# A change to a kernel

A Trainium2 kernel in raw Bass. Each change is traced through the code before it is run; then its result is given, and at the end why.

## The inputs

From the reference program:

~~~python
kernel_name = 'mk_seq_postln_d1_jaxref_r8_310f0e'
~~~

The reference program's inputs, by name, type and shape:

~~~text
L0_attn_x: float32 [16, 512, 128]
L0_attn_Wq: float32 [128, 128]
L0_attn_Wk: float32 [128, 128]
L0_attn_Wv: float32 [128, 128]
L0_attn_Wo: float32 [128, 128]
L0_attn_G1: float32 [128, 8]
L0_attn_G2: float32 [8, 128]
L0_attn_gamma: float32 [128]
L0_attn_beta: float32 [128]
L0_attn_theta: float32 [16, 1, 8]
L0_ffn_router_w: float32 [8, 128]
L0_ffn_rg: float32 [8, 128, 512]
L0_ffn_ru: float32 [8, 128, 512]
L0_ffn_rd: float32 [8, 512, 128]
L0_ffn_sg: float32 [128, 1024]
L0_ffn_su: float32 [128, 1024]
L0_ffn_sd: float32 [1024, 128]
~~~

## The kernel

This version passes the check below. Parts that the changes do not touch are left out, as marked.

~~~python
import concourse.bass as bass
from concourse import mybir
from contextlib import ExitStack
f32 = mybir.dt.float32
f32r = mybir.dt.float32r
bf16 = mybir.dt.bfloat16
i32 = mybir.dt.int32
u32 = mybir.dt.uint32
ALU = mybir.AluOpType
ACT = mybir.ActivationFunctionType
AX = mybir.AxisListType
P = 128
D = 128
B, S = 16, 512
NC = S // P
T = 64
NS = S // T - 1
H, HD = 16, 8
# ... lines 19 to 29 stand in the diff
EPS = 1e-5
EPS_RMS = 2.0 ** -23
# ... lines 32 to 35 left out
def build(nc, x, wqk, wvg, g1t, g2, wo, gamma, beta, theta, rwt, rg, ru, rd, sg, su, sd, out):
    x_v = x.rearrange("b (c p) d -> b p c d", p=P)
    out_v = out.rearrange("b (c p) d -> b p c d", p=P)
    ctx = ExitStack()
    with ctx:
        def sb(name, shape, dt=f32):
            return ctx.enter_context(nc.sbuf_tensor(name, shape, dt))
# ... lines 43 to 51 stand in the diff
        ones = sb("ones", [P, P], bf16)
        headmask = sb("headmask", [P, 2, 64])
# ... lines 54 to 60 left out
        empty = sb("empty", [P, CT * RW])
        zeros = sb("zeros", [P, D])
# ... lines 63 to 79 left out
        QT = sb("QT", [P, 2, 2, 2, 2 * P])
        KT = sb("KT", [P, 2, 2, S])
        QM = sb("QM", [P, 2, 2, 2, 2, 4, P])
        Kt = sb("Kt", [P, 2, NC, 256])
        VP = sb("VP", [P, 2, NC, 512])
# ... lines 85 to 87 left out
        th = sb("th", [P, 2, S])
        y2 = sb("y2", [P, NC, D])
        pos_n = y2[:].rearrange("p c d -> p (c d)")
        wv = sb("wv", [P, NC, D])
        s1 = sb("s1", [P, NC, D])
        before_f, g1t_s, g2_s = wv[:, 0], s1[0:8, 0], s1[0:8, 1]
        x1 = sb("x1", [P, 2, NC, RW])
        x1T = sb("x1T", [P, S])
        st = sb("st", [P, NC, 6])
# ... lines 97 to 111 left out
        slotv = sb("slotv", [P, NC, 8])
        pick = sb("pick", [P, 2 * NC, 8])
# ... lines 114 to 122 stand in the diff
        sf = sb("sf", [P, 2, S])
        xs = empty[:, 0:2 * S].rearrange("p (i c d) -> p i c d", i=2, c=NC)
        def flat(t):
            axes = "abcdef"[:len(t.shape) - 1]
            return t[:].rearrange(f"p {' '.join(axes)} -> p ({' '.join(axes)})")
        xg = flat(QM)[:, 0:2 * CT * RW].rearrange("p (e j d) -> p e j d", e=2, j=CT)
        ye = flat(VP)[:, 0:2 * CT * D].rearrange("p (e j d) -> p e j d", e=2, j=CT)
        wraw = flat(QT).rearrange("p (e g n) -> p e g n", e=2, g=2)
        wd = flat(KT)[:, 0:2 * FR].rearrange("p (e f d) -> p e f d", e=2, f=FR // P)
# ... lines 132 to 153 stand in the diff
        EB = [EB2[:, 0], EB2[:, 1], GB, UB]
        ld_w = sem("weights_loaded"); ld_q = sem("wqk_loaded"); ld_g = sem("wv_g1_g2_loaded"); ld_t = sem("theta_loaded"); z_vp = sem("values_cleared"); z_qm = sem("q_by_head_cleared"); ld_x = sem("x_loaded"); c_pool = sem("pool_constants"); c_id = sem("identity")
        c_dve = sem("dve_constants"); c_sin = sem("table_ready"); c_g = sem("g1g2_product"); c_warm = sem("act_table_warm")
        pe_xT = sem("x_transposed")
        pe_qk = sem("qk_projected")
        pe_vg = sem("vg_projected")
        pe_kt = sem("k_by_token")
        pe_E = sem("energies")
        pe_S = sem("state_summed")
        pe_av0 = sem("first_block_out")
        pe_av = sem("attention_out")
        pe_wo = sem("wo_projected")
        pe_x1T = sem("x1_transposed")
        pe_lg = sem("logits")
        pe_gt = sem("shared_gate")
        pe_up = sem("shared_up")
        pe_dn = sem("shared_down")
        a_x1h = sem("x1hi_ready"); v_x1l = sem("x1lo_ready"); a_sf = sem("shared_silu"); v_h = sem("shared_hidden"); v_xs = sem("shared_added")
        pe_pos = sem("positions")
        a_xhi = sem("xhi_ready"); a_silu = sem("silu_ready"); a_v = sem("v_ready"); a_th = sem("gate_ready")
        a_kt = sem("kt_ready"); a_out = sem("out_copied"); a_x1T = sem("x1T_ready"); a_tw = sem("route_tanh")
# ... lines 175 to 195 stand in the diff
                eng.wait_ge(s, value)
        def last(n):
            return min(n, B - 1)
        def within(b, lo, hi):
            return lo <= b <= hi
# ... lines 201 to 203 left out
        def shared_turn(b):
            if 2 <= b < FIRST_LATE + 2:
# ... lines 206 to 208 left out
        def no_ffn(b):
            return FIRST_LATE + 2 <= b < B
        def position_bank(b):
            if no_ffn(b):
                return GB[:, 0:8 * NC]
            return SBK[:, P:P + 8 * NC]
        def stage2(eng, step):
            for e in range(E):
                step(e, e % 2)
# ... lines 218 to 225 stand in the diff
            sp.dma_start(xin[:, 0], x_v[0]).then_inc(ld_x, 16)
            sp.dma_start(sq[:, 0], wqk).then_inc(ld_q, 16)
            sp.dma_start(theta_s[:], theta).then_inc(ld_t, 16)
            for dst, src in [(g1t_s, g1t), (g2_s, g2), (sq[:, 1, 0:D], wvg)]:
                sp.dma_start(dst, src).then_inc(ld_g, 16)
            for dst, src in [(bet[:], beta.rearrange("(o d) -> o d", o=1).broadcast_to([P, D])), (wo_s[:], wo), (rwt_s[:], rwt),
                             (gam[:], gamma.rearrange("(o d) -> o d", o=1).broadcast_to([P, D]))]:
                sp.dma_start(dst, src).then_inc(ld_w, 16)
            sp.wait_ge(ld_x, 16)
            sp.dma_start(xin[:, 1], x_v[1]).then_inc(ld_x, 16)
            sp.dma_start(sraw[0], sg).then_inc(s_ld, 16)
            sp.dma_start(sraw[1], su).then_inc(s_ld, 16)
# ... lines 238 to 244 stand in the diff
                sp.dma_start(wd[:, par], rd[e].rearrange("(f p) d -> p f d", p=P)).then_inc(e_ld, 16)
# ... lines 246 to 255 stand in the diff
                    need(sp, g_xb, b + 1)
# ... lines 257 to 267 stand in the diff
                    keep_sum(shared_turn(b - 1))
                if within(b, -1, 14):
# ... lines 270 to 273 left out
                    for g2 in (0, 1):
                        for h in range(8):
                            rows = slice(16 * h, 16 * h + 16)
                            sp.dma_start(QM[rows, 1 - par, g2, :, :, h % 4].rearrange("p t c n -> p (t c) n"),
                                         QT[rows, 1 - par, g2].rearrange("p t (c n) -> p (t c) n", c=2)).then_inc(g_qm[g2], 16)
                if b == B:
                    sp.wait_ge(pe_av, 4 * B)
                    load_weights(0, 0)
# ... lines 282 to 292 stand in the diff
            sp.wait_ge(e_ldx, 16)
            load_rows(1, 1)
            def step(e, par):
                if within(e, 0, E - 2):
                    need(sp, e_ld, 48 * (e + 1))
                    need(sp, e_w, 4 * e)
                    need(sp, e_dn, 3 * e)
                    load_weights(e + 1, 1 - par)
                if within(e, 0, E - 3):
                    need(sp, e_ldx, 16 * (e + 2))
                    need(sp, e_xT, 3 * (e + 1))
# ... lines 304 to 359 stand in the diff
            g.memset(ident[:], 0.0).then_inc(c_id, 1)
            gp.wait_ge(c_id, 1)
            g.affine_select(out=ident[:], in_=ident[:], compare_op=ALU.not_equal, fill=1.0, base=0,
                            pattern=[[-1, P]], channel_multiplier=1).then_inc(c_id, 1)
            g.memset(zeros[:], 0.0).then_inc(c_pool, 1)
# ... lines 365 to 367 left out
            gp.wait_ge(c_pool, 3)
            g.affine_select(out=bits[:], in_=bits[:], compare_op=ALU.is_ge, fill=0.0, base=0,
                            pattern=[[-16, 8]], channel_multiplier=1).then_inc(c_pool, 1)
            gp.wait_ge(c_pool, 4)
# ... lines 372 to 383 left out
            for n, rows in ((13, slice(0, T)), (14, slice(T, P))):
                gp.wait_ge(c_pool, n)
                g.affine_select(out=causal[rows], in_=causal[rows], compare_op=ALU.is_ge, fill=0.0, base=0,
                                pattern=[[1, T]], channel_multiplier=-1).then_inc(c_pool, 1)
            gp.wait_ge(c_pool, 15)
# ... lines 389 to 407 left out
            gp.wait_ge(ld_w, 4 * 16)
            def step(b, par):
# ... lines 410 to 417 left out
                if within(b, -1, 14):
                    need(gp, ld_x, 16 * (f + 1))
                    need(gp, v_ln, 8 * (f - 1))
                    g.tensor_tensor(xb[:, 1 - par], xin[:, 1 - par], bet[:].unsqueeze(1).broadcast_to([P, NC, D]),
                                    ALU.add).then_inc(g_xb, 1)
                if b == 1:
                    gp.wait_ge(s_ld, 48)
                    for i in (0, 1):
                        g.tensor_copy(ws_hi[:, i], sraw[i]).then_inc(s_w, 1)
                        gp.wait_ge(s_w, 2 * i + 1)
                        g.tensor_tensor(ws_lo[:, i], sraw[i], ws_hi[:, i].bitcast(f32), ALU.subtract).then_inc(s_w, 1)
                if b in (0, 1):
                    gp.wait_ge(c_pool, 24)
                    gp.wait_ge(g_qm[1], P * (b + 1))
                    for e in range(b * E // 2, (b + 1) * E // 2):
                        gp.dma_start(xg_r[e], empty[:]).then_inc(g_sc, 16)
                if within(b, 2, B + 1):
                    need(gp, g_sc, P * (b - 1))
# ... lines 436 to 441 stand in the diff
                                             oob_is_err=False).then_inc(g_sc, 16)
            stage1(gp, step)
            gp.wait_ge(pe_vg, 2 * B)
            def split(k, kp):
                for i in (0, 1):
                    need(gp, e_ld, 48 * (k + 1))
                    g.tensor_copy(we_hi[:, kp, i], wraw[:, kp, i]).then_inc(e_w, 1)
                    need(gp, e_w, 4 * k + 2 * i + 1)
# ... lines 450 to 490 stand in the diff
        def _(act):
            a = nc.scalar
            act.wait_ge(c_pool, 1)
            a.activation(warm[:], zeros[:, 0:1], ACT.Silu).then_inc(c_warm, 1)
            def clear(t, count):
                return a.activation(t.rearrange("p (a n) -> p a n", n=P), zeros[:].unsqueeze(1).broadcast_to([P, count // P, P]), ACT.Copy)
# ... lines 497 to 503 left out
            def copy_out(b, c, par):
                need(act, pe_av, 4 * b + c + 1)
                need(act, pe_wo, b - 1)
                a.activation(oT[:, par, P * c:P * (c + 1)], OB[:, P * c:P * (c + 1)], ACT.Copy).then_inc(a_out, 1)
            def values(f, par, i):
                need(act, pe_vg, 2 * f + i + 1)
                need(act, pe_av, 4 * (f - 1))
                for c in (0, 1):
                    src = PB[i][:, 256 * c:256 * c + D].rearrange("p (j i d) -> p j i d", j=4, i=4)
                    a.activation(vp_view(par, 2 * i + c), src, ACT.Copy).then_inc(a_v, 1)
                need(act, v_y, f - 1)
                src = PB[i][:].rearrange("p (c n) -> p c n", c=2)[:, :, D:2 * D]
                dst = th[:, par].rearrange("p (c n) -> p c n", c=NC)[:, 2 * i:2 * i + 2]
                a.activation(dst, src, ACT.Tanh, scale=0.5).then_inc(a_th, 1)
            def shared_silu(b, f, q=None):
                q = shared_turn(b) if q is None else q
                if q is not None:
                    need(act, pe_gt, 8 * q + f + 1)
                    need(act, v_h, 8 * q + f - 1)
                    a.activation(sf[:, f % 2], GB[:], ACT.Silu).then_inc(a_sf, 1)
            def step(b, par):
# ... lines 525 to 551 left out
                if b == -1:
                    clear(flat(QM)[:, 32 * P:64 * P], 32 * P).then_inc(z_qm, 1)
# ... lines 554 to 569 left out
                shared_silu(b, 5)
                if front:
                    for i in (0, 1):
                        need(act, pe_kt, 2 * f + i + 1)
                        need(act, pe_S, NS * (f - 1))
                        a.activation(Kt[:, fp, 2 * i:2 * i + 2], PB[i][:].rearrange("p (c n) -> p c n", c=2),
                                     ACT.Copy).then_inc(a_kt, 1)
                if core:
                    copy_out(b, 2, par)
                shared_silu(b, 6)
                if b == B + 1:
                    for f in TILES_B1:
# ... lines 582 to 588 stand in the diff
                        shared_silu(b, f, EARLY - 1)
            def vp_view(par, c):
                v = VP[:, par, c]
                return bass.AP(tensor=v.tensor, offset=v.offset, ap=[list(v.ap[0]), [128, 4], [40, 4], [1, 8]])
            stage1(act, step)
            def split_late(r, n):
                need(act, m_x1T, n)
                a.activation(x1T[:], PB[1][:], ACT.Copy).then_inc(m_a, 1)
                need(act, m_a, n)
                need(act, pe_up, 8 * r)
                a.activation(xhi[:, 1], x1T[:], ACT.Copy).then_inc(a_x1h, 1)
            def step(e, par):
                def split(k, kp, groups):
                    for i in groups:
                        t0, n = GROUPS[i]
                        need(act, e_xT, 3 * k + i + 1)
                        if i == 0:
                            need(act, e_gu, 12 * (k - 1))
                        a.activation(xgT_hi[:, kp, P * t0:P * (t0 + n)], PB[(3 * kp + i) % 2][:, 0:P * n],
                                     ACT.Copy).then_inc(e_hi, 1)
                def group(n):
                    for f in range(4):
                        k = 12 * e + 4 * n + f
                        need(act, e_gt, k + 1)
# ... lines 613 to 625 stand in the diff
                group(0)
                if within(e, 0, E - 2):
                    split(e + 1, 1 - par, (0, 1))
# ... lines 629 to 679 stand in the diff
            v = nc.vector
            n_c = [0]
            dve.sem_inc(v_pos, 2)
# ... lines 683 to 688 left out
            link(v.tensor_reduce(cosine[:], bits[:], AX.X, ALU.add))
            link(v.tensor_scalar(phase[:, 0:1], cosine[:], 0.25, None, ALU.mult))
# ... lines 691 to 695 left out
            v.tensor_tensor(xlo[:, 0], PB[0][:], xhi[:, 0].bitcast(f32), ALU.subtract).then_inc(v_xlo, 1)
# ... lines 697 to 713 left out
            def turn(f, fp, i):
                dst = QT[:, fp, :, i] if i < 2 else KT[:, fp, i % 2]
# ... lines 716 to 725 left out
            def mask(b, par, c, i):
                if within(b, 0, B - 1):
# ... lines 728 to 732 left out
                    if k < NS:
                        need(dve, pe_S, NS * b + k + 1)
                        need(dve, pe_av, 4 * (b - 1) + (k + 1) // 2 + 1)
                        v.tensor_tensor(SM[:, k], SBK[:, 0:128], headmask[:].rearrange("p t n -> p (t n)"),
                                        ALU.mult).then_inc(v_S, 1)
            def shared_add(par, q):
                if q is not None:
                    need(dve, pe_dn, q + 1)
                    need(dve, xs_free, q + 1)
                    v.tensor_tensor(xs[:, 1 - par], x1[:, 1 - par, :, 0:D],
                                    UB[:].rearrange("p (c d) -> p c d", c=NC), ALU.add).then_inc(v_xs, 1)
            def shared_hidden(b, f, q=None):
                q = shared_turn(b) if q is None else q
                if q is not None:
# ... lines 747 to 751 left out
                    v.tensor_tensor(hs[:, f], sf[:, f % 2], UB[:], ALU.mult).then_inc(v_h, 1)
            def moments(src, dst, n, s_bn, s_ag):
                for c in range(NC):
                    v.bn_stats(st[:, c], src[:, c]).then_inc(s_bn, 1)
                need(dve, s_bn, 4 * n + 4)
                for c in range(NC):
                    v.bn_aggr(dst[:, c], st[:, c]).then_inc(s_ag, 1)
                need(dve, s_ag, 4 * n + 4)
# ... lines 760 to 766 stand in the diff
                v.tensor_scalar(x1[:, buf, :, D], x1[:, buf, :, D], 2.0 * S, None, ALU.add).then_inc(v_tok, 1)
            def step(b, par):
                f, fp = b + 1, 1 - par
                front = within(b, -1, 14)
                back, route = within(b, 1, B), within(b, 2, B + 1)
                R = 9 * (b - 2)
                mask(b, par, 0, 0)
                if within(b, 0, 14):
                    need(dve, a_xhi, f + 1)
                    need(dve, pe_vg, 2 * f)
                    v.tensor_tensor(xlo[:, 0], PB[0][:], xhi[:, 0].bitcast(f32), ALU.subtract).then_inc(v_xlo, 1)
# ... lines 778 to 781 left out
                if q is not None:
                    need(dve, a_x1h, q + 1)
                    v.tensor_tensor(xlo[:, 1], x1T[:], xhi[:, 1].bitcast(f32), ALU.subtract).then_inc(v_x1l, 1)
# ... lines 785 to 827 left out
                if back:
# ... lines 829 to 834 left out
                    for c in range(NC):
                        v.scalar_tensor_tensor(s1[:, c], wv[:, c], rs[:, c:c + 1], xb[:, 1 - par, c], ALU.mult,
                                               ALU.add).then_inc(v_ln, 1)
# ... lines 838 to 844 left out
                if back:
                    need(dve, v_ln, 8 * b)
                    moments(s1, mv2, 2 * (b - 1) + 1, v_bn, v_ag)
                    v.tensor_scalar(vq[:, 0], mv2[:, :, 1], EPS, None, ALU.add).then_inc(v_M2, 1)
# ... lines 849 to 853 left out
                    v.tensor_tensor(vq[:, 1], vq[:, 1], mv2[:, :, 1], ALU.mult).then_inc(v_M2, 1)
                    need(dve, v_M2, 3 * (b - 1) + 3)
                    v.tensor_scalar(vq[:, 1], vq[:, 1], EPS_RMS, None, ALU.add).then_inc(v_ve, 1)
                if route:
                    need(dve, pe_pos, b - 1)
                    posb = position_bank(b).rearrange("p (c e) -> p c e", c=NC)
                    v.tensor_scalar(over[:], posb, float(CAP), FAR, ALU.is_ge, ALU.mult).then_inc(v_P, 1)
                    v.tensor_tensor(slotv[:], posb, eoff[:], ALU.add).then_inc(v_pos, 1)
                if not no_ffn(b):
                    mask(b, par, 3, 1)
                shared_hidden(b, 6)
                if route:
                    v.tensor_reduce(seen_f[:], mb[:].rearrange("p c e -> p e c"), AX.X, ALU.add).then_inc(v_P, 1)
                    need(dve, v_P, 5 * (b - 2) + 2)
                    need(dve, v_pos, b + 1)
                    v.tensor_tensor(slotv[:], slotv[:], over[:], ALU.add).then_inc(v_P, 1)
                    v.tensor_tensor(seen[:], seen[:], seen_f[:], ALU.add).then_inc(v_M, 1)
                    need(dve, v_P, 5 * (b - 2) + 3)
                    v.tensor_copy(x1[:, par, :, D + 1], ixf[:, 0]).then_inc(v_e0, 1)
                    for k in (0, 1):
                        v.tensor_tensor(pick[:, NC * k:NC * (k + 1)], oh[:, NC * k:NC * (k + 1)], slotv[:],
                                        ALU.mult).then_inc(v_M, 1)
# ... lines 876 to 886 stand in the diff
                    scale_x1(b, 1 - par)
                shared_hidden(b, 7)
                if b >= B:
                    for f in (TILES_B[1:], TILES_END)[b - B]:
                        shared_hidden(b, f, EARLY - 1)
                    if b == B + 1:
                        shared_add(par, EARLY - 1)
            stage1(dve, step)
# ... lines 895 to 908 stand in the diff
                        t0, n = GROUPS[i]
                        need(dve, e_hi, 3 * k + i + 1)
                        if i == 0:
                            need(dve, e_gu, 12 * (k - 1))
                        cols = slice(P * t0, P * (t0 + n))
                        v.tensor_tensor(xgT_lo[:, kp, cols], PB[(3 * kp + i) % 2][:, 0:P * n],
                                        xgT_hi[:, kp, cols].bitcast(f32), ALU.subtract).then_inc(e_lo, 1)
                def group(n):
                    hp = (n + par) % 2
                    for f in range(4):
                        k = 12 * e + 4 * n + f
                        w = P * GROUPS[n][1]
                        need(dve, e_silu, k + 1)
                        need(dve, e_gu, k + 1)
                        if f == 0:
# ... lines 924 to 929 stand in the diff
                if within(e, 0, E - 2):
                    split(e + 1, 1 - par, (0, 1))
# ... lines 932 to 962 stand in the diff
                    n = 8 * r + f
                    need(dve, a_sf, n + 1)
                    need(dve, pe_up, n + 1)
                    if f == 0:
                        need(dve, pe_dn, r)
                    v.tensor_tensor(hs[:, f], sf[:, f % 2], (UB[:], EB2[:, 1])[f % 2], ALU.mult).then_inc(v_h, 1)
                def split(n, r):
                    need(dve, a_x1h, r + 1)
# ... lines 971 to 1022 stand in the diff
            t = nc.tensor
            pe.wait_ge(c_id, 2)
            def three(dst, w_hi, w_lo, x_hi, x_lo):
                t.matmul(dst, w_hi, x_hi, start=True, stop=False)
                t.matmul(dst, w_hi, x_lo, start=False, stop=False)
                return t.matmul(dst, w_lo, x_hi, start=False, stop=True)
# ... lines 1029 to 1045 left out
            def step(b, par):
# ... lines 1047 to 1049 left out
                def energies(c):
# ... lines 1051 to 1055 left out
                    for t2 in (0, 1):
                        for s in (0, 1):
                            tok = slice(T * s, T * (s + 1))
                            for r in (0, 1):
                                rows = slice(64 * r, 64 * r + 64)
# ... lines 1061 to 1257 left out
            def step(e, par):
                def turn_rows(k, kp, groups):
                    need(pe, e_ldx, 16 * (k + 1))
                    for i in groups:
                        t0, n = GROUPS[i]
# ... lines 1263 to 1330 left out
def kernel(**inputs):
# ... lines 1332 to 1348 left out
    args = [nc.dram_tensor(k, v.shape, _mybir.dt.from_np(v.dtype), kind="ExternalInput").ap() for k, v in arrays.items()]
    args.append(nc.dram_tensor("out_x", (B, S, D), _mybir.dt.float32, kind="ExternalOutput").ap())
# ... lines 1351 to 1353 left out
~~~

## The check

Each version is built for the chip and then run in the instruction-level simulator with its race detector on. The run must end, and the outputs must be finite and agree with the reference within bounds. A version can fail by a data race, a semaphore race, a deadlock, NaN or inf, wrong values, a read of memory that it has not written, or a refusal by the build. The simulator fills memory that was never written with NaN and refuses most reads of bytes that still belong to an earlier tile. The race detector takes semaphore waits and drains, with what follows from them, as order. Queue order serves between TensorE's matmuls and transposes, except in the row-tile case below; on another engine it does not order a compute instruction's write after an earlier compute instruction's read, whatever the distance. It also counts as data races, when nothing orders them, two engines on one PSUM bank and 32-partition quadrant, reads included; two matmuls from different row tiles of one tiling mode into one bank and quadrant; and two Pool instructions in which different Q7 cores both read or both write the same 16 partitions, the cores being counted from each operand's start partition. A wait on an engine's compute instruction covers its earlier compute instructions. Most reads of SBUF or PSUM bytes last written under another tensor's name are refused, padding included.

## Change 1, to the kernel above

~~~diff
--- before.py
+++ after.py
@@ -19,11 +19,12 @@
 E, FR, FS = 8, 512, 1024
 CAP = int(1.25 * B * S / E)
 SLOTS = E * CAP
-RW = D + 2
+RW = D + 3
 NT = B * S
 NOWHERE = 4.0 * NT
 CT = CAP // P
 LATE = 5
+NB = 6
 FIRST_LATE = B - 1 - LATE
 EARLY = B - LATE
 GROUPS = [(0, 4), (4, 4), (8, 2)]
@@ -43,9 +44,9 @@
         def sem(name):
             return ctx.enter_context(nc.semaphore(name))
         xg_d = nc.dram_tensor("dispatched_rows", [SLOTS, RW], f32, kind="Internal").ap()
-        yd_d = nc.dram_tensor("expert_rows", [2 * NT, D], f32, kind="Internal").ap()
-        x1_d = nc.dram_tensor("x1_rows", [B, P, NC * D], f32, kind="Internal").ap()
-        weight_d = nc.dram_tensor("weights", [B, P, 2 * NC], f32, kind="Internal").ap()
+        sum_d = nc.dram_tensor("summed_rows", [NT, D], f32, kind="Internal").ap()
+        sum_b = sum_d.rearrange("(b p c) d -> b p (c d)", b=B, p=P)
+        x1_d = nc.dram_tensor("x1_rows", [LATE, P, NC * D], f32, kind="Internal").ap()
         ident = sb("ident", [P, P])
         causal = sb("causal", [P, T])
         before = sb("before", [P, P], bf16)
@@ -114,9 +115,7 @@
         slotf = sb("slotf", [P, 2 * NC])
         gap = sb("gap", [P, NC])
         gapr = sb("gapr", [P, NC])
-        tw = sb("tw", [P, NC])
         slot = sb("slot", [P, 2, 2 * NC], i32)
-        wts = sb("wts", [P, 2, 2 * NC])
         ws_hi = sb("ws_hi", [P, 2, FS], f32r)
         ws_lo = sb("ws_lo", [P, 2, FS], f32r)
         sd_s = sb("sd_s", [P, FS // P, D])
@@ -132,22 +131,16 @@
         he = sb("he", [P, 2, FR // P, S])
         sraw = [flat(he)[:, 0:FS], flat(he)[:, FS:2 * FS]]
         hs = flat(he).rearrange("p (f n) -> p f n", n=S)
-        ge = flat(QM)[:, 0:24 * P].rearrange("p (m k c d) -> p m k c d", m=3, k=2, c=NC)
-        xc = flat(QM)[:, 24 * P:36 * P].rearrange("p (m c d) -> p m c d", m=3, c=NC)
-        xo = flat(QM)[:, 36 * P:48 * P].rearrange("p (m c d) -> p m c d", m=3, c=NC)
-        x1t = flat(QM)[:, 48 * P:52 * P].rearrange("p (c d) -> p c d", c=NC)
-        y3 = [y2] + [flat(QM)[:, P * i:P * (i + 4)].rearrange("p (c d) -> p c d", c=NC) for i in (56, 60)]
-        x1a = flat(QM)[:, 52 * P:56 * P].rearrange("p (c d) -> p c d", c=NC)
+        ac = flat(QM)[:, 0:NB * NC * P].rearrange("p (i c d) -> p i c d", i=NB, c=NC)
+        x1t = flat(QM)[:, 60 * P:64 * P].rearrange("p (c d) -> p c d", c=NC)
         expert = sb("expert", [P, 1])
         second = sb("second", [P, CT])
-        goal = sb("goal", [P, CT])
+        share = sb("share", [P, 2, CT])
         goal_i = sb("goal_i", [P, 2, CT], i32)
-        w3 = [wv[:], s1[:], th[:, 0].rearrange("p (c d) -> p c d", c=NC)]
-        mv3 = sb("mv3", [P, 3, NC, 2])
-        minus_mean = sb("minus_mean", [P, 3, NC])
-        rs3 = sb("rs3", [P, 3, NC])
-        shift = sb("shift", [P, 3, NC])
-        wts3 = sb("wts3", [P, 3, 2 * NC])
+        mv3 = sb("mv3", [P, NB, NC, 2])
+        minus_mean = sb("minus_mean", [P, NB, NC])
+        rs3 = sb("rs3", [P, NB, NC])
+        shift = sb("shift", [P, NB, NC])
         EB2 = ctx.enter_context(nc.psum_tensor("energy_banks", [P, 2, 512], f32))
         banks = [ctx.enter_context(nc.psum_tensor(f"bank{i}", [P, 512], f32)) for i in range(6)]
         PB, OB, SBK, GB, UB = banks[0:2], banks[2], banks[3], banks[4], banks[5]
@@ -175,21 +168,21 @@
         v_xlo = sem("xlo_ready"); v_qk = sem("qk_turned"); v_mask = sem("energies_masked"); v_S = sem("state_masked")
         v_y = sem("gated"); v_bn = sem("stats"); v_ag = sem("moments"); v_ve = sem("variance_eps"); v_ln = sem("ln_steps")
         v_x1 = sem("x1_ready"); v_lg = sem("logits_copied"); v_rt = sem("route_steps"); v_M = sem("choices_ready")
-        v_gap = sem("gap_ready"); v_slot = sem("slots_ready"); v_pos = sem("positions_read"); v_wts = sem("weights_ready")
+        v_gap = sem("gap_ready"); v_slot = sem("slots_ready"); v_pos = sem("positions_read")
         v_e0 = sem("first_expert_noted"); v_tok = sem("tokens_noted")
         v_M2 = sem("mean_square_steps"); v_P = sem("slot_steps")
         g_xb = sem("x_beta"); g_r1 = sem("rstd1"); g_r2 = sem("rstd2")
         g_sc = sem("rows_dispatched")
         g_qm = (sem("q_by_head_first"), sem("q_by_head_second"))
-        sp_x1 = sem("sums_stored"); sp_rt = sem("route_stored"); xs_free = sem("sums_kept"); rt_free = sem("route_kept")
+        sp_x1 = sem("sums_stored"); xs_free = sem("sums_kept")
         e_ld = sem("expert_weights_loaded"); e_ldx = sem("expert_rows_loaded"); e_xT = sem("e_transposed"); e_gt = sem("e_gate"); e_gu = sem("e_up"); e_dn = sem("e_down")
         e_hi = sem("e_xhi"); e_lo = sem("e_xlo"); e_silu = sem("e_silu"); e_h = sem("e_hidden"); e_y = sem("e_copied")
         e_w = sem("e_weights_split"); s_ld = sem("shared_loaded"); s_w = sem("shared_split")
-        y_fill = sem("expert_rows_cleared"); e_ix = sem("e_goal_steps"); e_goal = sem("e_goals")
+        e_ix = sem("e_goal_steps"); e_goal = sem("e_goals")
         e_sc = (sem("e_scattered_even"), sem("e_scattered_odd"))
-        m_ld = [sem(f"m_loaded{i}") for i in range(3)]; m_st = [sem(f"m_stored{i}") for i in range(3)]
-        m_x1 = sem("m_x1_loaded"); m_x1a = sem("m_x1_to_add_loaded"); m_x1T = sem("m_x1_transposed"); m_a = sem("m_x1T_ready")
-        m_z = sem("m_sums"); m_s = sem("m_shift"); m_w1 = sem("m_weighted"); m_w = sem("m_first_sums"); sp_x1b = sem("x1_stored")
+        m_ld = [sem(f"m_loaded{i}") for i in range(NB)]; m_st = [sem(f"m_stored{i}") for i in range(NB)]
+        m_x1 = sem("m_x1_loaded"); m_x1T = sem("m_x1_transposed"); m_a = sem("m_x1T_ready")
+        m_s = sem("m_shift"); sp_x1b = sem("x1_stored")
         m_bn = sem("m_stats"); m_ag = sem("m_moments"); m_ve = sem("m_variance_eps"); m_r = sem("m_rstd"); m_o = sem("m_normed")
         def need(eng, s, value):
             if value > 0:
@@ -218,8 +211,15 @@
         def stage3(eng, group):
             for g in range(6):
                 group(g)
-        def sums_of(g):
-            return {0: (0, 1), 5: (-1, 0)}.get(g, (-1, 0, 1))
+        def late(i):
+            return B - 1 if i == LATE - 1 else FIRST_LATE + i
+        EARLY_SUMS = [m for m in range(B) if m not in [late(i) for i in range(LATE)]]
+        JOBS = [[(m, False) for m in EARLY_SUMS[0:2]]]
+        for g in range(1, LATE):
+            JOBS.append([(late(g - 1), True)] + [(m, False) for m in EARLY_SUMS[3 * g - 1:3 * g + 2]])
+        JOBS.append([(late(LATE - 1), True)])
+        FIRST_JOB = [sum(len(x) for x in JOBS[:g]) for g in range(LATE + 1)]
+        ALL_JOBS = [j for x in JOBS for j in x]
         block = ctx.enter_context(nc.Block())
         @block.sync
         def _(sp):
@@ -238,7 +238,6 @@
             sp.dma_start(sd_s[:], sd.rearrange("(f p) d -> p f d", p=P)).then_inc(s_ld, 16)
             sp.wait_ge(c_pool, 1)
             sp.sem_inc(xs_free, 2)
-            sp.sem_inc(rt_free, 2)
             def load_weights(e, par):
                 sp.dma_start(wraw[:, par, 0], rg[e]).then_inc(e_ld, 16)
                 sp.dma_start(wraw[:, par, 1], ru[e]).then_inc(e_ld, 16)
@@ -246,10 +245,7 @@
             def load_rows(e, par):
                 sp.dma_start(xg[:, par], xg_r[e]).then_inc(e_ldx, 16)
             xg_r = xg_d.rearrange("(e p j) d -> e p j d", e=E, p=P)
-            fill_r = yd_d.rearrange("(b p j) d -> b p j d", b=B, p=P)
             def step(b, par):
-                if within(b, 0, B - 1):
-                    sp.dma_start(fill_r[b], zeros[:].unsqueeze(1).broadcast_to([P, 2 * NT // (B * P), D])).then_inc(y_fill, 16)
                 if within(b, 0, 13):
                     need(sp, ld_x, 16 * (b + 2))
                     need(sp, pe_xT, b + 1)
@@ -257,11 +253,13 @@
                     sp.dma_start(xin[:, par], x_v[b + 2]).then_inc(ld_x, 16)
                 if (FIRST_LATE + 2 <= b < B or b == B + 1):
                     need(sp, v_x1, 4 * (b - 1))
-                    sp.dma_start(x1_d[b - 2].rearrange("p (c d) -> p c d", c=NC), x1[:, par, :, 0:D]).then_inc(sp_x1b, 16)
-                    need(sp, sp_x1b, 16 * min(b - 2 - FIRST_LATE + 1, LATE))
+                    n = min(b - 2 - FIRST_LATE + 1, LATE)
+                    for dst in (sum_b[b - 2], x1_d[n - 1]):
+                        sp.dma_start(dst.rearrange("p (c d) -> p c d", c=NC), x1[:, par, :, 0:D]).then_inc(sp_x1b, 16)
+                    need(sp, sp_x1b, 32 * n)
                 def keep_sum(q):
                     need(sp, v_xs, q + 1)
-                    sp.dma_start(x1_d[b - 3], xs[:, 1 - par].rearrange("p c d -> p (c d)")).then_inc(sp_x1, 16)
+                    sp.dma_start(sum_b[b - 3], xs[:, 1 - par].rearrange("p c d -> p (c d)")).then_inc(sp_x1, 16)
                     need(sp, sp_x1, 16 * (q + 1))
                     sp.sem_inc(xs_free, 1)
                 if shared_turn(b - 1) is not None:
@@ -282,11 +280,6 @@
                 if b == B + 1:
                     sp.wait_ge(g_sc, P * (B + 1))
                     load_rows(0, 0)
-                if within(b, 2, B + 1):
-                    need(sp, v_wts, b - 1)
-                    sp.dma_start(weight_d[b - 2], wts[:, par]).then_inc(sp_rt, 16)
-                    need(sp, sp_rt, 16 * (b - 1))
-                    sp.sem_inc(rt_free, 1)
                 if b == B + 1:
                     keep_sum(EARLY - 1)
             stage1(sp, step)
@@ -304,56 +297,32 @@
                     need(sp, e_goal, e + 1)
                     load_rows(e + 2, par)
             stage2(sp, step)
-            ge_r = yd_d.rearrange("(m p c) d -> m p (c d)", p=P, c=NC)
-            def load_batch(m, i):
-                if m != B - 1:
-                    sp.dma_start(xc[:, i].rearrange("p c d -> p (c d)"), x1_d[m]).then_inc(m_ld[i], 16)
-                for k in (0, 1):
-                    sp.dma_start(ge[:, i, k].rearrange("p c d -> p (c d)"), ge_r[m + k * B]).then_inc(m_ld[i], 16)
-                sp.dma_start(wts3[:, i], weight_d[m]).then_inc(m_ld[i], 16)
-            def load_x1(dst, r, s):
-                sp.dma_start(dst.rearrange("p c d -> p (c d)"), x1_d[r]).then_inc(s, 16)
+            def load_x1(n):
+                need(sp, m_x1T, n - 1)
+                sp.dma_start(x1t.rearrange("p c d -> p (c d)"), x1_d[n - 1]).then_inc(m_x1, 16)
+            def load_sums(n):
+                if n < B:
+                    need(sp, m_st[n % NB], 16 * (n // NB))
+                    sp.dma_start(ac[:, n % NB].rearrange("p c d -> p (c d)"), sum_b[ALL_JOBS[n][0]]).then_inc(m_ld[n % NB], 16)
             sp.wait_ge(e_goal, E)
             sp.wait_ge(e_xT, 3 * E)
-            load_x1(x1t, FIRST_LATE, m_x1)
-            load_x1(x1a, FIRST_LATE, m_x1a)
-            sp.wait_ge(m_x1T, 1)
-            load_x1(x1t, FIRST_LATE + 1, m_x1)
+            load_x1(1)
+            load_x1(2)
             sp.wait_ge(e_sc[0], 16 * CT * E // 2)
             sp.wait_ge(e_sc[1], 16 * CT * E // 2)
-            for i in range(3):
-                sp.sem_inc(m_st[i], 16)
-            load_batch(B - 2, 0)
-            load_batch(0, 1)
+            for n in range(NB):
+                load_sums(n)
             def group(g):
-                q = EARLY + g
-                def late(i):
-                    return B - 1 if i == LATE - 1 else FIRST_LATE + i
                 if within(g, 1, LATE - 2):
-                    need(sp, m_x1T, g + 1)
-                    load_x1(x1t, late(g + 1), m_x1)
-                for j in range(3 if within(g, 0, 4) else 2):
-                    n = 3 * g + j
-                    def load_next():
-                        if within(n, 0, B - 3):
-                            need(sp, m_z, 4 * n)
-                            load_batch(n + 1 if n < B - 3 else B - 1, (j + 2) % 3)
-                    if g < 4 or j > 0:
-                        load_next()
-                    if j == 0 and within(g, 1, 4):
-                        need(sp, v_xs, q)
-                        sp.dma_start(x1_d[late(g - 1)], xs[:, 0].rearrange("p c d -> p (c d)")).then_inc(sp_x1, 16)
-                        load_x1(x1a, late(g), m_x1a)
-                        need(sp, sp_x1, 16 * q)
-                    if g == 4 and j == 0:
-                        load_next()
-                    if within(n, 1, B):
-                        need(sp, m_o, 4 * n + 4)
-                        m = n - 2 if 1 < n < B else {1: B - 2, B: B - 1}[n]
-                        sp.dma_start(out_v[m], xo[:, (j + 2) % 3]).then_inc(m_st[(j + 2) % 3], 16)
+                    load_x1(g + 2)
+                for k, (m, is_late) in enumerate(JOBS[g]):
+                    n = FIRST_JOB[g] + k
+                    need(sp, m_o, 4 * (n + 1))
+                    sp.dma_start(out_v[m], ac[:, n % NB]).then_inc(m_st[n % NB], 16)
+                    load_sums(n + NB)
             stage3(sp, group)
-            for i, n in enumerate((6, 5, 5)):
-                sp.wait_ge(m_st[i], 16 * (n + 1))
+            for i in range(NB):
+                sp.wait_ge(m_st[i], 16 * len(range(i, B, NB)))
         @block.gpsimd
         def _(gp):
             g = nc.gpsimd
@@ -436,6 +405,7 @@
                     need(gp, v_slot, b - 1)
                     need(gp, v_e0, b - 1)
                     need(gp, v_tok, b - 1)
+                    need(gp, a_tw, b - 1)
                     for j in range(2 * NC):
                         g.indirect_dma_start(out=xg_d, out_offset=bass.IndirectOffsetOnAxis(ap=slot[:, par, j:j + 1], axis=0),
                                              in_=x1[:, par, j % NC, :], in_offset=None, bounds_check=SLOTS - 1,
@@ -450,41 +420,27 @@
                     g.tensor_tensor(we_lo[:, kp, i], wraw[:, kp, i], we_hi[:, kp, i].bitcast(f32),
                                     ALU.subtract).then_inc(e_w, 1)
             split(0, 0)
-            gp.wait_ge(y_fill, 16 * B)
+            gp.wait_ge(sp_x1, 16 * EARLY)
+            gp.wait_ge(sp_x1b, 32 * LATE)
             def step(e, par):
                 if within(e, 0, E - 2):
                     split(e + 1, 1 - par)
                 need(gp, e_goal, e + 1)
+                need(gp, e_sc[1 - par], 8 * CT * (e + par))
                 for n, (t0, cnt) in enumerate(GROUPS):
                     need(gp, e_y, 3 * e + n + 1)
                     for t in range(t0, t0 + cnt):
-                        g.indirect_dma_start(out=yd_d, out_offset=bass.IndirectOffsetOnAxis(ap=goal_i[:, par, t:t + 1], axis=0),
-                                             in_=ye[:, par, t, :], in_offset=None, bounds_check=2 * NT - 1,
-                                             oob_is_err=False).then_inc(e_sc[par], 16)
+                        g.indirect_dma_start(out=sum_d, out_offset=bass.IndirectOffsetOnAxis(ap=goal_i[:, par, t:t + 1], axis=0),
+                                             in_=ye[:, par, t, :], in_offset=None, bounds_check=NT - 1,
+                                             oob_is_err=False, compute_op=ALU.add).then_inc(e_sc[par], 16)
             stage2(gp, step)
             def group(g):
-                def first_sum(j):
-                    m, i = 3 * g + j, j % 3
-                    final = m == B - 1
-                    need(gp, m_ld[i], 64 * (g + (0 if j < 0 else 1 if j < 3 else 2)) - (16 if final else 0))
-                    need(gp, m_z, 4 * (m - 1))
-                    x_in = xs[:, 0] if final else xc[:, i]
-                    nc.gpsimd.tensor_tensor(w3[i], ge[:, i, 0], wts3[:, i, 0:NC].unsqueeze(2).broadcast_to([P, NC, D]),
-                                            ALU.mult).then_inc(m_w1, 1)
-                    need(gp, m_w1, m + 1)
-                    if final:
-                        need(gp, v_xs, B)
-                    nc.gpsimd.tensor_tensor(w3[i], w3[i], x_in, ALU.add).then_inc(m_w, 1)
-                if g == 0:
-                    first_sum(0)
-                for j in sums_of(g):
-                    m, i = 3 * g + j, j % 3
-                    if within(m, 0, B - 2):
-                        first_sum(j + 1)
-                    need(gp, m_ve, 2 * (m + 1))
-                    need(gp, m_o, 4 * (m - 1))
+                for n in range(FIRST_JOB[g], FIRST_JOB[g] + len(JOBS[g])):
+                    i = n % NB
+                    need(gp, m_ve, 2 * (n + 1))
+                    need(gp, m_o, 4 * (n - NB + 1))
                     nc.gpsimd.tensor_tensor(rs3[:, i], ve[:], minus_half[:, 0:NC], ALU.pow).then_inc(m_r, 1)
-                    need(gp, m_r, m + 1)
+                    need(gp, m_r, n + 1)
                     nc.gpsimd.tensor_tensor(shift[:, i], minus_mean[:, i], rs3[:, i], ALU.mult).then_inc(m_s, 1)
             stage3(gp, group)
         @block.scalar
@@ -582,7 +538,7 @@
                         shared_silu(b, f, EARLY - 1)
                 if within(b, 2, B + 1):
                     need(act, v_gap, b - 1)
-                    a.activation(tw[:], gapr[:], ACT.Tanh, scale=0.5).then_inc(a_tw, 1)
+                    a.activation(x1[:, par, :, D + 2], gapr[:], ACT.Tanh, scale=0.5).then_inc(a_tw, 1)
                 shared_silu(b, 7)
                 if b >= B:
                     for f in (TILES_B, TILES_END)[b - B]:
@@ -613,13 +569,6 @@
                         need(act, e_h, k - 1)
                         w = P * GROUPS[n][1]
                         a.activation(sq[:, f % 2, 0:w], EB[f % 2][:, 0:w], ACT.Silu).then_inc(e_silu, 1)
-                def rows(n):
-                    t0, cnt = GROUPS[n]
-                    need(act, e_dn, 3 * e + n + 1)
-                    if n == 0:
-                        need(act, e_sc[par], 8 * CT * (e - par))
-                    a.activation(ye[:, par, t0:t0 + cnt], (OB, SBK)[(n + par) % 2][:, 0:P * cnt].rearrange("p (t d) -> p t d", t=cnt),
-                                 ACT.Copy).then_inc(e_y, 1)
                 last_one = e == E - 1
                 if e == 0:
                     split(0, 0, (0, 1, 2))
@@ -629,51 +578,38 @@
                 group(1)
                 if within(e, 0, E - 2):
                     split(e + 1, 1 - par, (2,))
-                if last_one:
-                    rows(0)
                 group(2)
                 if last_one:
                     need(act, e_gu, 12 * E)
                     split_late(EARLY, 1)
-                else:
-                    rows(0)
-                rows(1)
-                rows(2)
             stage2(act, step)
-            act.sem_inc(m_o, 4)
             def group(g):
                 r = EARLY + g
-                def normed(j, cs=range(NC)):
-                    m = 3 * g + j
-                    need(act, m_s, m + 1)
-                    need(act, m_st[j % 3], 16 * (g + (j == 0)))
+                def normed(n, cs=range(NC)):
+                    i = n % NB
+                    need(act, m_s, n + 1)
                     for c in cs:
-                        a.activation(xo[:, j % 3, c], y3[j % 3][:, c], ACT.Identity, scale=rs3[:, j % 3, c:c + 1],
-                                     bias=shift[:, j % 3, c:c + 1]).then_inc(m_o, 1)
+                        a.activation(ac[:, i, c], ac[:, i, c], ACT.Identity, scale=rs3[:, i, c:c + 1],
+                                     bias=shift[:, i, c:c + 1]).then_inc(m_o, 1)
                 def shared_silu(f):
                     need(act, pe_gt, 8 * r + f + 1)
                     need(act, v_h, 8 * r + f - 1)
                     a.activation(sf[:, f % 2], (GB[:], EB2[:, 0])[f % 2], ACT.Silu).then_inc(a_sf, 1)
-                if g == 5:
-                    normed(-2)
-                    normed(-1)
-                    normed(0)
-                    return
-                if g == 0:
-                    for f in range(8):
-                        shared_silu(f)
-                    split_late(r + 1, 2)
-                    normed(0)
+                n = FIRST_JOB[g]
+                if g == LATE:
+                    normed(n)
                     return
                 for f in range(8):
                     shared_silu(f)
-                    if f in (1, 2):
-                        normed(-2, ((0, 1), (2, 3))[f - 1])
-                    if f in (4, 5):
-                        normed(-1, ((0, 1), (2, 3))[f - 4])
-                if within(g, 0, 3):
+                    if g > 0:
+                        normed(n - 1 + f // 4, (f % 4,))
+                if within(g, 0, LATE - 2):
                     split_late(r + 1, g + 2)
-                normed(0)
+                if g == 0:
+                    normed(n)
+                elif g < LATE - 1:
+                    normed(n + 1)
+                    normed(n + 2)
             stage3(act, group)
         @block.vector
         def _(dve):
@@ -760,7 +696,7 @@
             def scale_x1(b, buf):
                 need(dve, g_r2, b)
                 need(dve, g_sc, P * (b - 1))
-                need(dve, sp_x1b, 16 * min(b - 2 - FIRST_LATE, LATE - 1))
+                need(dve, sp_x1b, 32 * min(b - 2 - FIRST_LATE, LATE - 1))
                 for c in range(NC):
                     v.tensor_scalar(x1[:, buf, c, 0:D], s1[:, c], mv2[:, c, 0:1], rr[:, buf, 0, c:c + 1],
                                     ALU.subtract, ALU.mult).then_inc(v_x1, 1)
@@ -876,11 +812,7 @@
                     need(dve, v_M, 6 * (b - 2) + 6)
                     v.tensor_reduce(slotf[:], pick[:], AX.X, ALU.add).then_inc(v_P, 1)
                     need(dve, v_P, 5 * (b - 2) + 4)
-                    need(dve, rt_free, b - 1)
                     v.tensor_scalar(slot[:, par], slotf[:], float(SLOTS), None, ALU.min).then_inc(v_slot, 1)
-                    need(dve, a_tw, b - 1)
-                    v.tensor_scalar(wts[:, par, 0:NC], tw[:], 0.5, 0.5, ALU.mult, ALU.add).then_inc(v_P, 1)
-                    v.tensor_scalar(wts[:, par, NC:2 * NC], tw[:], -0.5, 0.5, ALU.mult, ALU.add).then_inc(v_wts, 1)
                 if b == B:
                     shared_hidden(b, TILES_B[0], EARLY - 1)
                 if back and not no_ffn(b):
@@ -895,14 +827,17 @@
             def step(e, par):
                 def goals(k, kp):
                     need(dve, e_ldx, 16 * (k + 1))
-                    v.tensor_scalar(second[:], xg[:, kp, :, D + 1], expert[:, 0:1], float(NT), ALU.not_equal,
+                    v.tensor_scalar(second[:], xg[:, kp, :, D + 1], expert[:, 0:1], 2.0, ALU.is_equal,
                                     ALU.mult).then_inc(e_ix, 1)
-                    need(dve, e_ix, 3 * k + 1)
-                    v.tensor_tensor(goal[:], second[:], xg[:, kp, :, D], ALU.add).then_inc(e_ix, 1)
+                    need(dve, e_ix, 4 * k + 1)
+                    v.scalar_tensor_tensor(second[:], second[:], 1.0, xg[:, kp, :, D + 2], ALU.subtract,
+                                           ALU.mult).then_inc(e_ix, 1)
                     v.tensor_scalar(expert[:], expert[:], 1.0, None, ALU.add).then_inc(e_ix, 1)
-                    need(dve, e_ix, 3 * k + 3)
+                    need(dve, e_ix, 4 * k + 3)
+                    v.tensor_scalar(share[:, kp], second[:], 0.5, 0.5, ALU.mult, ALU.add).then_inc(e_ix, 1)
+                    need(dve, e_ix, 4 * k + 4)
                     need(dve, e_sc[kp], 8 * CT * (k - kp))
-                    v.tensor_scalar(goal_i[:, kp], goal[:], NOWHERE, None, ALU.min).then_inc(e_goal, 1)
+                    v.tensor_scalar(goal_i[:, kp], xg[:, kp, :, D], NOWHERE, None, ALU.min).then_inc(e_goal, 1)
                 goals(e, par)
                 def split(k, kp, groups):
                     for i in groups:
@@ -924,6 +859,13 @@
                             need(dve, e_dn, 3 * e + n - 1)
                         v.tensor_tensor(he[:, hp, f, 0:w], sq[:, f % 2, 0:w], EB[2 + f % 2][:, 0:w],
                                         ALU.mult).then_inc(e_h, 1)
+                def rows(n):
+                    t0, cnt = GROUPS[n]
+                    need(dve, e_dn, 3 * e + n + 1)
+                    if n == 0:
+                        need(dve, e_sc[par], 8 * CT * (e - par))
+                    v.tensor_tensor(ye[:, par, t0:t0 + cnt], (OB, SBK)[(n + par) % 2][:, 0:P * cnt].rearrange("p (t d) -> p t d", t=cnt),
+                                    share[:, par, t0:t0 + cnt].unsqueeze(2).broadcast_to([P, cnt, D]), ALU.mult).then_inc(e_y, 1)
                 if e == 0:
                     split(0, 0, (0, 1, 2))
                 group(0)
@@ -932,31 +874,26 @@
                 group(1)
                 if within(e, 0, E - 2):
                     split(e + 1, 1 - par, (2,))
+                rows(0)
                 group(2)
+                rows(1)
+                rows(2)
             stage2(dve, step)
             def group(g):
                 r = EARLY + g
-                def weighted(j):
-                    m, i = 3 * g + j, j % 3
-                    need(dve, m_w, m + 1)
-                    need(dve, m_o, 4 * (m - 1))
+                def stats(n):
+                    need(dve, m_ld[n % NB], 16 * (n // NB + 1))
+                    need(dve, m_ag, 4 * n)
                     for c in range(NC):
-                        v.scalar_tensor_tensor(y3[i][:, c], ge[:, i, 1, c], wts3[:, i, NC + c:NC + c + 1], w3[i][:, c],
-                                               ALU.mult, ALU.add).then_inc(m_z, 1)
-                def stats(j):
-                    m = 3 * g + j
-                    need(dve, m_z, 4 * m + 4)
-                    need(dve, m_ag, 4 * m)
-                    for c in range(NC):
-                        v.bn_stats(st[:, c], y3[j % 3][:, c]).then_inc(m_bn, 1)
-                def spread(j):
-                    m = 3 * g + j
-                    i = j % 3
-                    need(dve, m_bn, 4 * m + 4)
+                        v.bn_stats(st[:, c], ac[:, n % NB, c]).then_inc(m_bn, 1)
+                def spread(n):
+                    i = n % NB
+                    need(dve, m_bn, 4 * n + 4)
+                    need(dve, m_s, n - NB + 1)
                     for c in range(NC):
                         v.bn_aggr(mv3[:, i, c], st[:, c]).then_inc(m_ag, 1)
-                    need(dve, m_ag, 4 * m + 4)
-                    need(dve, m_r, m)
+                    need(dve, m_ag, 4 * n + 4)
+                    need(dve, m_r, n)
                     v.tensor_scalar(minus_mean[:, i], mv3[:, i, :, 0], -1.0, None, ALU.mult).then_inc(m_ve, 1)
                     v.tensor_scalar(ve[:], mv3[:, i, :, 1], EPS, None, ALU.add).then_inc(m_ve, 1)
                 def hidden(f):
@@ -971,52 +908,26 @@
                     v.tensor_tensor(xlo[:, 1], x1T[:], xhi[:, 1].bitcast(f32), ALU.subtract).then_inc(v_x1l, 1)
                 def added(r, n):
                     need(dve, pe_dn, r + 1)
-                    need(dve, m_x1a, 16 * n)
-                    need(dve, sp_x1, 16 * r)
-                    v.tensor_tensor(xs[:, 0], x1a, UB[:].rearrange("p (c d) -> p c d", c=NC), ALU.add).then_inc(v_xs, 1)
+                    need(dve, m_ld[n % NB], 16 * (n // NB + 1))
+                    v.tensor_tensor(ac[:, n % NB], ac[:, n % NB], UB[:].rearrange("p (c d) -> p c d", c=NC), ALU.add).then_inc(v_xs, 1)
+                    need(dve, v_xs, r + 1)
+                n = FIRST_JOB[g]
                 if g == 0:
                     split(0, r)
-                    for f in range(8):
+                else:
+                    added(r - 1, n)
+                for f in range(8):
+                    if g < LATE:
                         hidden(f)
-                    weighted(0)
-                    split(1, r + 1)
-                    stats(0)
-                    spread(0)
-                    added(r, 1)
-                    weighted(1)
-                    stats(1)
-                    spread(1)
-                    return
-                if g == 5:
-                    weighted(-1)
-                    stats(-1)
-                    spread(-1)
-                    added(r - 1, g)
-                    weighted(0)
-                    stats(0)
-                    spread(0)
-                    return
-                hidden(0)
-                weighted(-1)
-                hidden(1)
-                stats(-1)
-                hidden(2)
-                spread(-1)
-                hidden(3)
-                weighted(0)
-                hidden(4)
-                stats(0)
-                hidden(5)
-                spread(0)
-                hidden(6)
-                hidden(7)
-                weighted(1)
-                if within(g, 0, 3):
+                    if g > 0 and f == 0:
+                        stats(n)
+                    if g > 0 and f == 1:
+                        spread(n)
+                if within(g, 0, LATE - 2):
                     split(g + 1, r + 1)
-                stats(1)
-                spread(1)
-                if within(g, 0, 3):
-                    added(r, g + 1)
+                for k in range(n + (g > 0), n + len(JOBS[g])):
+                    stats(k)
+                    spread(k)
             stage3(dve, group)
         @block.tensor
         def _(pe):
~~~

### Trace

1. Hunks in order.
 - Constants: `RW` goes from 130 to 131, `NB = 6` is new.
 - DRAM: `yd_d` and `weight_d` go; `sum_d` [8192,128] arrives; `x1_d` shrinks to 5 batches.
 - SBUF: `tw`, `wts`, `goal`, `wts3` go; `share` arrives; `ac` (QM columns 0:3072) and `x1t` (QM 7680:8192) replace `ge`, `xc`, `xo`, `x1a`, `y3`.
 - Semaphores: `v_wts`, `sp_rt`, `rt_free`, `y_fill`, `m_z`, `m_w1`, `m_w`, `m_x1a` go; `m_ld`, `m_st` become six each.
 - Job lists: `JOBS`, `FIRST_JOB`, `ALL_JOBS` replace `sums_of`.
 - SP: the fills and the weight store go; sums are stored to `sum_b`, late x1 to both `sum_b` and `x1_d`; the last stage loads and stores `ac`.
 - Pool: a wait on `a_tw` before dispatch; scatters become accumulates into `sum_d` with a wait on the other parity; the last stage keeps only pow and shift.
 - ACT: the tanh writes `x1[:, par, :, D + 2]`; `rows` leaves ACT; the norm is in place on `ac`.
 - DVE: `scale_x1` waits in 32s; the route tail loses two weight instructions and two waits; `goals` builds `share`; `rows` arrives; the last stage is rewritten.

2. Storage. `ac` takes 6*4*128 = 3072 of QM's 8192 columns, and `x1t` ends at 8192, with no overlap. `xg` takes 2*10*131 = 2620 columns under `ac`. The loads come after `sp.wait_ge(e_goal, E)` and `sp.wait_ge(e_xT, 3 * E)`, so both readers of `xg` are done. SBUF growth is under two hundred bytes a partition; the total cannot be formed.

3. Is the weight right? For a first choice, `D+1` equals `expert`, so `second` = 2, then (2-1)*tw, then share = 0.5+0.5tw. For a second choice it is (0-1)*tw, giving 0.5-0.5tw. Both match the removed `wts` formulas. The row index `D` has the layout b, p, c, as `ge_r` and now `sum_b` use it.

4. `goals` counts: four `e_ix` increments (compare, subtract-multiply, expert step, share). The waits are 4k+1, 4k+3 and 4k+4. For k=0: 1, 3, 4; for k=7: 29, 31, 32. These agree. `share[:, kp]` is rewritten two experts after its readers in `rows`; the `e_ix` waits of the expert between cover those earlier DVE reads.

5. Accumulating scatters. The Trainium skill's DMA page warns that an accumulate reads its destination and writes it later, so a concurrent write is lost, and that indices must be unique within one DMA. A token occurs once per expert. Between experts stands `need(gp, e_sc[1 - par], 8 * CT * (e + par))`: e=1 waits for 160 on the even semaphore, e=2 for 160 on the odd one, e=7 for 640 on the even one. A step adds 10*16 = 160, so each value is the full count. The base sums are stored first, by `sp_x1` 16*11 and `sp_x1b` 32*5.

6. `rows` on DVE. `rows(0)` waits `e_dn` 3e+1, the same value that `group(2)` waits at f=0, so its place ahead of `group(2)` adds no PE dependency. `ye` reuse waits `e_sc[par]` 80*(e-par), which is 160 for e=2 and 3. The instruction takes one PSUM tensor and one SBUF broadcast, which is legal.

7. The route tail, by removed instruction. The removed `wts` lines carried increments as well as waits. The first one was `v.tensor_scalar(wts[:, par, 0:NC], ...).then_inc(v_P, 1)`; the second incremented `v_wts`. Does anything still count on that `v_P` increment?

8. `v_P` per route step before the change: `over` 1, `seen_f` 2, `slotv` add 3, `slotf` reduce 4, weight line 5. The waits in the same step are `5 * (b - 2) + 2`, `5 * (b - 2) + 3` and `5 * (b - 2) + 4`, which fit exactly five per step. The first two are in code outside the diff; the third is a context line of the diff. None has become `4 * (b - 2)`.

9. By hand after the change. b=2: `over` gives 1, `seen_f` gives 2, wait 2 passes; `slotv` gives 3, wait 3 passes; `slotf` gives 4, wait 4 passes. The step ends at 4.
 b=3: `over` gives 5, `seen_f` gives 6, then `need(dve, v_P, 7)`. The value is 6. The next `v_P` increment is the `slotv` add, behind this wait on the same queue.

10. Could another increment supply the missing one? A number of DVE lines are left out. A per-step `v_P` increment there would have made six per step in the passing version, letting `+2` pass before `seen_f` in later steps, and an initial one would let `+2` pass early at b=2. The printed five match the constants with no surplus. The `need` helper waits for any positive value, so 7 is a real wait.

11. Consequences. DVE stops in step b=3, so `v_slot` stays at 1. Pool needs `v_slot` b-1 = 2 at b=3 and stops. SP needs later `v_x1` and `v_xs`, ACT the next `v_gap`, and PE later DVE results. Nothing else can raise `v_P`.

12. Remaining places, briefly. `gapr` loses its direct wait on `a_tw` in DVE; the waits that would stand in are partly in left-out lines, so nothing rests on them. The `slot` rewrite is still behind the `g_sc` wait of the previous step's `scale_x1`. Jobs count 2+4+4+4+1+1 = 16, with three early sums for each of g=1 to 3: `EARLY_SUMS` has 11 = 2+3+3+3 and there are 5 late ones. `m_st` finals are 16*3 for i<4 and 16*2 for the others.

13. Weighing. The `v_P` shortfall is certain on every schedule: it is a DVE wait on DVE's own later instruction, met at the second routed batch, long before the new accumulates or the last stage run. No race found in the printed lines precedes it. The forecast is a deadlock at b=3, with `v_P` at 6 and 7 awaited.

Verdict before the run: it deadlocks (chance of passing: 3 in 100).

### Result

The version deadlocked.

~~~text
DeadlockException: Deadlock detected!
simulate(): machine quiescent with 40 timeline(s) still parked — deadlock:
  Core 0: DVE waits for an instruction of its own.
  Core 0: DVE is stuck at I-3873 (EventSemaphore, just before kernel.py:805): slot_steps (Sem160) is 6 and must be >= 7. DVE I-3874 (TensorTensor, kernel.py:805) would add 1, but comes 1 instruction after this wait, on the same engine; 57 more instructions
~~~

## Trying a fix

Steps 7 to 9 found this fault: `slot_steps`, alias `v_P`, is 6 at b=3, while DVE must see 7 before its own `slotv` add. The removed `wts` line's fifth increment must return, and its `a_tw` wait kept `gapr` until ACT had read it.

~~~diff
--- before.py
+++ after.py
@@ -814,4 +814,6 @@
                     need(dve, v_P, 5 * (b - 2) + 4)
                     v.tensor_scalar(slot[:, par], slotf[:], float(SLOTS), None, ALU.min).then_inc(v_slot, 1)
+                    need(dve, a_tw, b - 1)
+                    dve.sem_inc(v_P, 1)
                 if b == B:
                     shared_hidden(b, TILES_B[0], EARLY - 1)
~~~

Each route step again adds five to `v_P`, so b=3 starts at 5 and reaches 7 after `seen_f`, whatever left-out waits use that base. The increment follows the wait for four, so it cannot satisfy it early. The `a_tw` wait stood here before and needs only the earlier `v_gap`. A risk left is how the detector treats the accumulating scatters, none of which has run yet. Chance of passing: 77 in 100.

The patched version passed the check.

The pass confirms that five `v_P` increments per routed step end the deadlock; it was not run on a chip. The fault is cured. "must return" is too strong: a stride of 4 in the three printed waits is another place to mend. The `a_tw` wait puts back an order of DVE behind ACT's tanh that the change had removed, and no run tested it alone. A left-out wait on `v_P`, if there is one, would need the same stride. "Needs only the earlier `v_gap`" is too narrow: ACT's tanh also stands behind what comes earlier on ACT's queue, such as `shared_silu(b, 6)`, which in some steps waits for `pe_gt` and `v_h`.

## Why change 1 failed

Rule, from the code and the message: a wait must be reachable by increments that do not stand behind it on the same engine. Before the change, the first weight line closed each routed step's count, so the stride of the waits matched the increments.

A chip would hang too (not run): the Trainium skill's page on debugging hangs lists an unsatisfiable set of semaphore waits as a cause.

The trace in hindsight. Steps 8 and 9 decided it, and they hold. Step 10 inferred from the old constants that the left-out DVE lines hold no further `v_P` increment; the reported value bears this out up to b=3. Step 11's account of ACT's next `v_gap` rests on left-out lines. Step 12 left the lost `a_tw` wait on `gapr` open; the patched version restores that wait, so its pass does not show whether the wait is needed. The trace named no second fault, and the patched version met none in the check.

To carry over. When a change deletes an instruction that increments a counting semaphore inside a loop, recount the increments per trip and compare them with the stride of every wait on that semaphore, including waits outside the diff, at the second trip.
